# Cross-attention, state-space mixing, self-attention and a sixteen-expert feed-forward block

A Trainium2 kernel in raw Bass, and a series of changes to it. Each change is traced through the code, then its result is given.

The kernel gives each engine one instruction stream, and named semaphores order every hand-over between streams. In the expert stage the sync engine loads weight halves into three rotating `EW` buffers, and the tensor engine works through eight expert pairs: `pair_up` fills banks 4 to 6, the scalar engine applies Gelu, transposed blocks return through banks 3 and 7, and `pair_down` writes 64 main rows per expert to bank `m % 2` and 16 tail rows per expert to bank 2. The scalar engine copies these sums into the double buffers `Y` and `YT`, counts the copies on `y_sb`, and stores pairs 0 to 6 to `yrows` under `st_y0` or `st_y1`. The Pool engine gathers the stored rows into `GA` once those counts are complete. The last pair is not stored; closing matmuls with `OWM` and `OWT` apply it straight from `Y` and `YT`.

## The inputs

The reference program's inputs, by name, type and shape:

~~~text
x: float32 [4, 128, 512]
ctx_768: float32 [4, 2048, 384]
mask_BxS_bf1: bool [4, 128]
mask_BxS2_bf1: bool [4, 2048]
L0_xattn_Wq: float32 [512, 128]
L0_xattn_Wk: float32 [384, 128]
L0_xattn_Wv: float32 [384, 512]
L0_xattn_W_film_in: float32 [512, 1024]
L0_xattn_b_film_in: float32 [1024]
L0_xattn_W_film_out: float32 [512, 1024]
L0_xattn_b_film_out: float32 [1024]
L0_xattn_g_norm_in: float32 [512]
L0_xattn_b_norm_in: float32 [512]
L0_xattn_g_norm_out: float32 [512]
L0_xattn_b_norm_out: float32 [512]
L0_xattn_g_ffn: float32 [512]
L0_xattn_b_ffn: float32 [512]
L0_xattn_W1: float32 [512, 2048]
L0_xattn_b1: float32 [2048]
L0_xattn_W2: float32 [2048, 512]
L0_xattn_b2: float32 [512]
L0_xattn_log_dt: float32 [512]
L0_xattn_A_re: float32 [512, 64]
L0_xattn_A_im: float32 [512, 64]
L0_xattn_C_re: float32 [512, 64]
L0_xattn_C_im: float32 [512, 64]
L0_xattn_D_skip: float32 [512]
L0_xattn_mod_gate: float32 []
L0_attn_Wq: float32 [512, 512]
L0_attn_Wk: float32 [512, 512]
L0_attn_Wv: float32 [512, 512]
L0_attn_Wo: float32 [512, 512]
L0_ffn_gate_w: float32 [16, 512]
L0_ffn_w1: float32 [16, 512, 1024]
L0_ffn_w2: float32 [16, 1024, 512]
~~~

## The kernel

This version passes the check below. Parts that the changes do not touch are left out, as marked.

~~~python
import math
from contextlib import ExitStack
import numpy as np
import concourse.bass as bass
from concourse import mybir
P = 128
B, T, D = 4, 128, 512
G, DV = 2048, 384
XH, DH = 4, 32
TOPK = 32
NCH = 32
NST = 64
HID = 4 * D
NH = 16
E, F, CAP = 16, 1024, 80
KD = D // P
KV = DV // P
GC, GT = G // 512, G // P
NT = B * XH
LA, LB = 8, 16
SCALE = 1.0 / math.sqrt(DH)
EPS = 1e-5
MASKED = -1.0e30
TAKEN = -3.0e38
ROUND = float(1.5 * 2 ** 23)
TWO_PI = 6.283185
NSLOT = E * CAP
NROW = NSLOT + 2 * B * T
NXC = NSLOT // P
NPAIR, ROWS, TAIL = E // 2, 64, CAP - 64
FIRST = 2 * CAP + TAIL
XCH = [1] + [min((2 * CAP * (m + 1) + TAIL - 1) // P + 1, NXC) for m in range(1, NPAIR)] + [NXC]
GRP = [3 + 3 * m + XCH[m] - XCH[0] for m in range(NPAIR + 1)]
UP = [max(2 * m - 1, 0) for m in range(NPAIR)]
DOWN = [min(2 * m + 2, 2 * NPAIR - 1) for m in range(NPAIR)]
NPH, NSC = NT // 2, 5
VECS = ("b2", "g_out", "b_out")
PROJ = [("v", 0), ("v", 1), ("v", 2), ("q", 0), ("k", 0), ("v", 3)] + [(a, u) for u in range(1, 4) for a in "qk"]
PROJ_BANK = [6, 7, 6, 7, 6, 7, 6, 7, 6, 7, 6, 7]
CONST = {}
# ... lines 41 to 46 left out
NCONST = _at
NEAR = CONST["fxa"][0]
def shape_constants():
    c = np.zeros((P, NCONST), np.float32)
    def put(name, a):
        at, w = CONST[name]
        c[:, at:at + w] = a
# ... lines 54 to 85 left out
def sums_until(i):
    return 3 * (i // XH) + max(i % XH, 1)
def build(nc, I, out, xrows, yrows, kdram):
    fp32, bf16, u32, u8 = mybir.dt.float32, mybir.dt.bfloat16, mybir.dt.uint32, mybir.dt.uint8
    ALU, ACT, AX = mybir.AluOpType, mybir.ActivationFunctionType, mybir.AxisListType
    ctx = ExitStack()
    with ctx:
        def sb(name, shape, dt=fp32):
            return ctx.enter_context(nc.sbuf_tensor(name, shape, dt))
        class Sems(dict):
            def __missing__(self, name):
                self[name] = ctx.enter_context(nc.semaphore(name))
                return self[name]
        S_ = Sems()
        X = sb("X", [P, B, D])
        XT = sb("XT", [P, B, D])
        TT = sb("TT", [P, KD, D])
        QT = sb("QT", [P, B * T])
        CST = sb("CST", [P, NCONST])
        KA = sb("KA", [P, D])
        KP = sb("KP", [P, D])
        KB = sb("KB", [P, D])
        WQ = sb("WQ", [P, KD, P])
        WK = sb("WK", [P, KV, P])
        CCT = sb("CCT", [P, KV, B * T])
        CC = sb("CC", [P, DV])
        MU8 = sb("MU8", [P, G], u8)
        MROW = sb("MROW", [P, G], bf16)
        ONEB = sb("ONEB", [P, P], bf16)
        V32 = sb("V32", [P, 4, TOPK])
        FL = sb("FL", [P, 4])
        FQ = sb("FQ", [32, 4])
        SELB = sb("SELB", [P, B], bf16)
        FT = sb("FT", [32, 32])
        FTT = sb("FTT", [32, 32])
        FM = sb("FM", [1, 1], u32)
        EV = sb("EV", [P, TOPK])
        SM = sb("SM", [P, 4, 4])
        BN = sb("BN", [P, B, 6])
        MV = sb("MV", [P, B, 2])
        VE = sb("VE", [P, B])
        RS = sb("RS", [P, B])
        TM8 = sb("TM8", [P, B], u8)
        TM = sb("TM", [P, B])
        MG = sb("MG", [P, 1])
        DSK = sb("DSK", [P, KD])
        B1 = sb("B1", [P, HID // P])
        GFF = sb("GFF", [P, KD])
        BFF = sb("BFF", [P, KD])
# ... lines 135 to 138 left out
        PR = sb("PR", [P, B, E])
# ... lines 140 to 142 left out
        OH = sb("OH", [P, B, 2, E])
        PICK = sb("PICK", [P, B, E], bf16)
        TRIB = sb("TRIB", [P, P], bf16)
        RT = sb("RT", [P, B, E])
        RF = sb("RF", [P, B, E])
        R2 = sb("R2", [P, B, 2])
        SL = sb("SL", [P, B, 2])
        SLU = sb("SLU", [P, B, 2], u32)
        WT2 = sb("WT2", [P, B, 2])
        WS = sb("WS", [P, B, 4])
        EV3 = sb("EV3", [P, 1])
        GWT = sb("GWT", [P, KD, E])
        SCU = sb("SCU", [P, B, 2], u32)
        SC2 = sb("SC2", [P, B, 2])
        OKW = sb("OKW", [P, B, 2])
        LW = sb("LW", [P, B, 2])
        LS = sb("LS", [P, B, 2])
        IDB = sb("IDB", [P, P], bf16)
        CMB = sb("CMB", [P, P], bf16)
        WM = sb("WM", [P, 4, B])
        AR_W = 37888
        AR = sb("AR", [P, AR_W])
# ... lines 165 to 173 left out
        CTX = at(0, GT, DV)
        CXT = [at(6144, KV, 512), at(7680, KV, 512), at(0, KV, 512), at(1536, KV, 512)]
        KT = [at(9216, G), at(11264, G)]
        SC = [at(13312 + 2048 * n, G) for n in range(NSC)]
        W = [at(23552, G), X[:, :, :].rearrange("p b d -> p (b d)")]
        DS = TT[:, :, :].rearrange("p k d -> p (k d)")
        AT = at(25600, GT, P)
        XW = at(25600, G)
        ABC = at(25600, 4, D)
        SA = [at(31744 + 512 * n, D) for n in range(4)] + [CCT[:, n, :] for n in range(3)] \
            + [TT[:, n, :] for n in range(3)] + [at(31744 + 512 * n, D) for n in range(2)]
        ZT = at(27648, LB, P)
        MGN = at(29696, LB, P)
        PM = at(31744, P, LA)
        PW = at(32768, P, LA)
        AL, UT, A1, A2 = (at(33792 + 512 * n, D) for n in range(4))
        ZA = at(35840, P, LA)
        MA = at(36864, P, LA)
        KRAW = QT[:, :].rearrange("p (a b) -> p a b", b=P)
        KTD, DTE, RDEN = KA, KA, KP
        CAND = [KA[:, n * 256:(n + 1) * 256].rearrange("p (a b) -> p a b", b=8) for n in range(2)]
        RD = KP[:, :].rearrange("p (a b) -> p a b", b=LB)
        GRPS = P // 16
        GD = KB[:, :]
        WV = at(11264, KV, D)
        WFI = [at(6144 + 2 * D * k, 2 * D) for k in range(KD)]
        WFO = [at(o, 2 * D) for o in (19456, 20480, 13312, 14336)]
        G_IN, B_IN = at(10240, D), at(10752, D)
        BFI, BFO = at(29696, 2, D), at(30720, 2, D)
        CTT, XL = at(15360, KD, B * T), at(17408, B, D)
        U, US = [at(35840 + 512 * n, D) for n in range(4)], at(35328, D)
        GEL = at(0, HID // P, B * T)
        VEC = {n: at(11264 + 512 * k, D) for k, n in enumerate(VECS)}
        W1 = at(21504, KD, HID)
        W2 = at(29696, HID // P, D)
        WTR = at(21504, 4, KD, D)
        QA, KS, VA = at(29696, KD, B * T), at(31744, KD, B * T), at(33792, B, D)
        PB = at(35840, 4, B * T)
        PBT = at(13824, 4, B * T)
        ARC, AO = at(9728, B * T), at(19456, KD, B * T)
        ZRO = at(5632, D)
        XG = at(15872, NXC, D)
        XET = at(8192, KD, NSLOT + TAIL)
        EW = [at(0, 2, KD * F), at(29696, 2, KD * F), at(21504, 2, KD * F)]
        EW1 = [w.rearrange("p a (k n) -> p a k n", k=KD) for w in EW]
        EW2 = [w.rearrange("p a (k n) -> p a k n", k=F // P) for w in EW]
        GA = at(15872, B, 2, D)
        H, HTL = CCT[:, 0:2, :].rearrange("p a b -> p (a b)"), CCT[:, 2, :]
        HT = TT[:, 0:2, :].rearrange("p a (b c) -> p (a b) c", c=P)
        HTT = TT[:, 2, :].rearrange("p (a b) -> p a b", b=P)
        YT = [TT[:, 3, 0:256], TT[:, 3, 256:512]]
        Y = [XT[:, 0, :], XT[:, 1, :]]
        OWM, OWT = XT[:, 2, :], [XT[:, 3, :], KA[:, :]]
        OHF = at(13824, B, FIRST)
        OHM = KP[:, :].rearrange("p (a b) -> p a b", b=P)
        OHT = [v[:, :].rearrange("p (a b) -> p a b", b=P) for v in (KB, QT)]
        def c(name, rows=P):
            o, w = CONST[name]
            return CST[0:rows, o:o + w]
        ident = c("ident")
        PS = ctx.enter_context(nc.psum_tensor("PS", [P, 8, 512], fp32))
        block = ctx.enter_context(nc.Block())
        class Chain:
            def __init__(self, eng, name):
                self.eng, self.sem, self.n = eng, S_[name], 0
            def __call__(self, ins):
                self.n += 1
                ins.then_inc(self.sem, 1)
                self.eng.wait_ge(self.sem, self.n)
        @block.sync
        def _(eng):
            def load(dst, src, sem):
                eng.dma_start(dst, src).then_inc(S_[sem], 16)
            ctxv = I["ctx"].rearrange("b (j p) d -> b p j d", p=P)
            cxtv = I["ctxT"].rearrange("b (j p) g -> b p j g", p=P)
            def load_ctxT(n):
                b, k = divmod(n, GC)
                load(CXT[n if n < 4 else n % 2], cxtv[b, :, :, k * 512:k * 512 + 512],
                     f"ld_cxt{n if n < 4 else n % 2}")
            def load_ctx(b):
                for k in range(GC):
                    load(CTX[:, 4 * k:4 * k + 4, :], ctxv[b, :, 4 * k:4 * k + 4, :], f"ld_ctx{k}")
# ... lines 256 to 333 left out
            def load_half(s):
                for x in range(2):
                    if s in UP:
                        load(EW1[s % 3][:, x, :, :], w1v[2 * UP.index(s) + x], f"ld_e{s % 3}")
                    else:
                        load(EW2[s % 3][:, x, :, :], w2v[2 * DOWN.index(s) + x], f"ld_e{s % 3}")
# ... lines 340 to 348 left out
            for h in range(NXC // 2):
                lo = max(2 * h, 1)
                load(XG[:, lo:2 * h + 2, :], xgv[:, lo:2 * h + 2, :], f"ld_xg{h}")
            for s in range(3, 2 * NPAIR):
                if s - 3 in UP:
                    eng.wait_ge(S_["m1_ps"], UP.index(s - 3) + 1)
                else:
                    eng.wait_ge(S_["m2_ps"], DOWN.index(s - 3) + 1)
                load_half(s)
            for b in range(B):
# ... lines 359 to 362 left out
        def _(eng):
            link = Chain(eng, "pool_chain")
            def rstd(n, lo=0, hi=B):
                eng.wait_ge(S_["var"], n)
                eng.tensor_tensor(RS[:, lo:hi], VE[:, lo:hi], c("mhalf")[:, lo:hi], ALU.pow).then_inc(S_["rstd"], 1)
            def add_head(i):
# ... lines 369 to 372 left out
                if h == 1:
                    if b:
                        eng.wait_ge(S_["at_ps"], 4 * b)
                    else:
                        eng.wait_ge(S_["q_ps"], 2)
                    for half in (slice(0, G // 2), slice(G // 2, G)):
                        last = eng.tensor_tensor(DS[:, half], W[0][:, half], W[1][:, half], ALU.add)
                    last.then_inc(S_["added"], 1)
                else:
                    eng.wait_ge(S_["added"], sums_until(i) - 1)
                    for half in (slice(0, G // 2), slice(G // 2, G)):
                        last = eng.tensor_tensor(DS[:, half], DS[:, half], W[i % 2][:, half], ALU.add)
                    last.then_inc(S_["added"], 1)
            def fractions(q):
                eng.wait_ge(S_["whole"], q + 1)
                eng.tensor_tensor(ZA, ZA, MA, ALU.subtract).then_inc(S_["frac"], 1)
                for half in (slice(0, LB // 2), slice(LB // 2, LB)):
                    last = eng.tensor_tensor(ZT[:, half, :], ZT[:, half, :], MGN[:, half, :], ALU.subtract)
                last.then_inc(S_["frac"], 1)
# ... lines 392 to 401 left out
            def powers(q):
                eng.wait_ge(S_["swap"], 32 * (q + 1))
                a1, a2 = (v[:, q * P:(q + 1) * P].unsqueeze(2).broadcast_to([P, P, LA]) for v in (A1, A2))
                link(eng.tensor_tensor(PM, PM, a1, ALU.mult))
                link(eng.tensor_tensor(PW, PW, a2, ALU.mult))
                eng.tensor_tensor(PM, PM, PW, ALU.subtract).then_inc(S_["powers"], 1)
            def gains(b):
                eng.wait_ge(S_["xn"], b + 1)
                link(eng.tensor_tensor(XL[:, b, :], XL[:, b, :], G_IN, ALU.mult))
                eng.tensor_tensor(XL[:, b, :], XL[:, b, :], B_IN, ALU.add).then_inc(S_["xlg"], 1)
# ... lines 412 to 482 left out
                rstd(8 + 2 * b, b, b + 1)
                rstd(9 + 2 * b, b, b + 1)
            for b in range(B):
                rstd(16 + b, b, b + 1)
            eng.wait_ge(S_["st_zero"], 16)
            eng.wait_ge(S_["slots"], 1)
            for b in range(B):
                for k in range(2):
                    eng.indirect_dma_start(xrows, bass.IndirectOffsetOnAxis(ap=SCU[:, b, k:k + 1], axis=0),
                                           XL[:, b, :], None).then_inc(S_["st_x"], 16)
            eng.wait_ge(S_["gslots"], 1)
            eng.wait_ge(S_["xg_ps"], NXC - 1)
            eng.wait_ge(S_["st_y0"], 16 * 6 * (NPAIR // 2))
            eng.wait_ge(S_["st_y1"], 16 * 6 * (NPAIR // 2 - 1))
            for b in range(B):
                for k in range(2):
                    eng.indirect_dma_start(GA[:, b, k, :], None, yrows, bass.IndirectOffsetOnAxis(
                        ap=SLU[:, b, k:k + 1], axis=0)).then_inc(S_[f"ld_g{b}"], 16)
        @block.scalar
        def _(eng):
            link = Chain(eng, "act_chain")
            def columns(b, bank, ps, done):
                eng.wait_ge(S_[ps], b + 1)
                eng.activation(TT[:, :, b * T:(b + 1) * T], PS[:, bank, :].rearrange("p (a b) -> p a b", b=T),
                               ACT.Copy).then_inc(S_[done], 1)
            def context_keys(b, chunks):
                for k in chunks:
                    n = GC * b + k
                    eng.wait_ge(S_["kt_ps"], n + 1)
                    if k == 0 and b >= 2:
                        eng.wait_ge(S_["s_ps"], 2 * GC * (b - 1))
                    eng.activation(KT[b % 2][:, k * 512:(k + 1) * 512], PS[:, 4 + n % 2, :], ACT.Copy)\
                       .then_inc(S_["kt_sb"], 1)
            def scores(m, chunks):
                for k in chunks:
                    n = GC * m + k
                    eng.wait_ge(S_["s_ps"], n + 1)
                    for j in range(2):
                        i = 2 * m + j
                        if k == 0 and i >= NSC:
                            eng.wait_ge(S_["masked"], i - NSC + 1)
                        eng.activation(SC[i % NSC][:, k * 512:(k + 1) * 512], PS[:, 2 * (k % 2) + j, :], ACT.Copy)\
                           .then_inc(S_["s_sb"], 1)
            def exponentials(m):
                eng.wait_ge(S_["topk"], m + 1)
                pair = [(i, V32[:, i % 4, :], SM[:, i % 4, :]) for i in (2 * m, 2 * m + 1)]
                for i, v, a in pair:
                    link(eng.activation(a[:, 0:1], v[:, 0:1], ACT.Copy, scale=-SCALE))
                for i, v, a in pair:
                    link(eng.activation(EV[:, :], v, ACT.Exp, bias=a[:, 0:1], scale=SCALE, accum_out=a[:, 1:2]))
# ... lines 533 to 541 left out
            def attended_rows(b, part):
                for k in part:
                    eng.wait_ge(S_["at_ps"], 4 * b + k + 1)
                    if b and k == 0:
                        eng.wait_ge(S_["cc_ps"], b)
                    eng.activation(AT[:, 4 * k:4 * k + 4, :], PS[:, 5 + k % 2, :]
                                   .rearrange("p (a b) -> p a b", b=P), ACT.Copy).then_inc(S_["at_sb"], 1)
            def attended(b):
                eng.wait_ge(S_["cc_ps"], b + 1)
                eng.activation(CC[:, :], PS[:, 6, 0:DV], ACT.Copy, scale=TM[:, b:b + 1]).then_inc(S_["cc_sb"], 1)
                eng.wait_ge(S_["cct_ps"], b + 1)
                eng.activation(CCT[:, :, b * T:(b + 1) * T], PS[:, 6, 0:DV].rearrange("p (a b) -> p a b", b=P),
                               ACT.Copy).then_inc(S_["cct_sb"], 1)
            def lag_turns(q):
                ut = UT[:, q * P:(q + 1) * P]
                if q:
                    eng.wait_ge(S_["g_ps"], q)
                for k in range(LA):
                    eng.activation(ZA[:, :, k], ut, ACT.Identity, bias=c("off1"), scale=float(LB * k))
            def step_turns(q):
                ut = UT[:, q * P:(q + 1) * P]
                for k in range(LB):
                    last = eng.activation(ZT[:, k, :], ut, ACT.Identity, bias=c("off1"), scale=float(k))
                last.then_inc(S_["turn"], 1)
            def powers(q):
# ... lines 567 to 576 left out
                last.then_inc(S_["trig"], 1)
            def text_columns(b, bank):
                eng.wait_ge(S_["tr_ps"], b + 1)
                eng.activation(TT[:, :, b * T:(b + 1) * T], PS[:, bank, :].rearrange("p (a b) -> p a b", b=T),
                               ACT.Copy).then_inc(S_["tr_sb"], 1)
            eng.wait_ge(S_["ld_x"], 16)
            eng.dma_start(DTE[:, :], I["log_dt"].partition_broadcast(P)).then_inc(S_["ld_dt"], 16)
# ... lines 584 to 591 left out
            eng.wait_ge(S_["q_ps"], 1)
            eng.activation(QT[:, 0:T], PS[:, 6, 0:T], ACT.Copy).then_inc(S_["q_sb"], 1)
            eng.wait_ge(S_["ut"], 1)
            lag_turns(0)
# ... lines 596 to 606 left out
            for m in range(NPH + 1):
# ... lines 608 to 628 left out
                else:
# ... lines 630 to 636 left out
                    if m == 0:
                        for b in range(1, B):
                            text_columns(b, (5, 7)[b % 2])
                        eng.wait_ge(S_["q_ps"], 2)
                        eng.activation(QT[:, T:B * T], PS[:, 6, T:B * T], ACT.Copy).then_inc(S_["q_sb"], 1)
                    if m == 2:
                        eng.wait_ge(S_["ld_small"], 16 * 7)
                        link(eng.activation(TM[:, :], TM8[:, :], ACT.Copy))
                    if 2 <= q < 4:
                        attended(q - 2)
# ... lines 647 to 650 left out
            for k in range(KD):
                eng.wait_ge(S_["ct_ps"], k + 1)
                eng.activation(CTT[:, k, 0:3 * T], PS[:, k, 0:3 * T], ACT.Copy, scale=MG[:, 0:1])\
                   .then_inc(S_["ct_sb"], 1)
            eng.wait_ge(S_["ld_bf"], 32)
            for v in (BFI, BFO):
                eng.activation(v[:, 0, :], v[:, 0, :], ACT.Identity, bias=c("one"), scale=MG[:, 0:1])\
                   .then_inc(S_["gate"], 1)
                eng.activation(v[:, 1, :], v[:, 1, :], ACT.Copy, scale=MG[:, 0:1]).then_inc(S_["gate"], 1)
            attended_rows(3, range(4))
            attended(3)
            eng.wait_ge(S_["kt2_ps"], 1)
            eng.activation(KTD[:, :], PS[:, 5, :], ACT.Copy).then_inc(S_["ktd"], 1)
            eng.wait_ge(S_["ct_ps"], KD + 1)
            eng.activation(CTT[:, :, 3 * T:B * T], PS[:, 0, :].rearrange("p (a b) -> p a b", b=T),
                           ACT.Copy, scale=MG[:, 0:1]).then_inc(S_["ct_sb"], 1)
            eng.wait_ge(S_["spec_ps"], 1)
            for dst, bank in ((KA, 4), (KP, 5), (KB, 7)):
                eng.activation(dst[:, :], PS[:, bank, :], ACT.Copy).then_inc(S_["spec"], 1)
            def ffn_columns(b):
                eng.wait_ge(S_["th_ps"], b + 1)
                for k in range(KD):
                    last = eng.activation(TT[:, k, b * T:(b + 1) * T], PS[:, 5, k * P:(k + 1) * P], ACT.Identity,
                                          bias=BFF[:, k:k + 1], scale=GFF[:, k:k + 1])
                last.then_inc(S_["th_sb"], 1)
# ... lines 676 to 684 left out
            def projected(n):
                a, u = PROJ[n]
                dst = {"q": QA, "k": KS, "v": VA}[a]
                eng.wait_ge(S_["qkv_ps"], n + 1)
                eng.activation(dst[:, u, :], PS[:, PROJ_BANK[n], :], ACT.Copy).then_inc(S_["qkv_sb"], 1)
            def exponents(u):
                for j in range(4):
                    eng.wait_ge(S_["a_shift"], 4 * u + j + 1)
                    eng.activation(PB[:, j, :], PB[:, j, :], ACT.Exp, scale=SCALE).then_inc(S_["a_exp"], 1)
            def row_reciprocals(u):
                eng.wait_ge(S_["av_ps"], u + 1)
                if u:
                    eng.wait_ge(S_["ao_sb"], u)
                link(eng.activation(ARC, PS[:, 7, :], ACT.Ln))
                eng.activation(ARC, ARC, ACT.Exp, scale=-1.0).then_inc(S_["a_rec"], 1)
            def weights(u, part):
                for j in part:
                    eng.wait_ge(S_["pt_ps"], 4 * u + j + 1)
                    if u and j == 0:
                        eng.wait_ge(S_["av_ps"], u)
                    eng.activation(PBT[:, j, :], PS[:, 4 + j % 2, :], ACT.Copy).then_inc(S_["pt_sb"], 1)
            for n in range(3):
                projected(n)
# ... lines 708 to 733 left out
            for j in range(2):
                eng.wait_ge(S_["first_ps"], j + 1)
                eng.activation(XET[:, 2 * j:2 * j + 2, 0:FIRST], PS[:, j, 0:2 * FIRST]
                               .rearrange("p (a b) -> p a b", b=FIRST), ACT.Copy).then_inc(S_["first_sb"], 1)
            def pair_gelu(m):
                eng.wait_ge(S_["m1_ps"], m + 1)
                if m:
                    eng.wait_ge(S_["ht_ps"], 3 * m)
                eng.activation(H[:, 0:512], PS[:, 4, :], ACT.Gelu).then_inc(S_["h_sb"], 1)
                eng.activation(H[:, 512:1024], PS[:, 5, :], ACT.Gelu).then_inc(S_["h_sb"], 1)
                eng.activation(HTL, PS[:, 6, :], ACT.Gelu).then_inc(S_["h_sb"], 1)
            pair_gelu(0)
            for m in range(NPAIR):
                if m + 1 < NPAIR:
                    pair_gelu(m + 1)
                y, yt, st = Y[m % 2], YT[m % 2], f"st_y{m % 2}"
                eng.wait_ge(S_["m2_ps"], m + 1)
                if m >= 2:
                    eng.wait_ge(S_[st], 16 * 6 * (m // 2))
                eng.activation(y, PS[:, m % 2, :], ACT.Copy).then_inc(S_["y_sb"], 1)
                eng.activation(yt, PS[:, 2, 0:256], ACT.Copy).then_inc(S_["y_sb"], 1)
                if m + 1 < NPAIR:
                    eng.wait_ge(S_["y_sb"], 2 * (m + 1))
                    for x in range(2):
                        r = (2 * m + x) * CAP
                        eng.dma_start(yrows[r:r + ROWS, :], y[ROWS * x:ROWS * x + ROWS, :]).then_inc(S_[st], 16)
                        for n in range(2):
                            q = ROWS * x + 32 * n
                            eng.dma_start(yrows[r + ROWS:r + CAP, 256 * n:256 * n + 256], yt[q:q + TAIL, :])\
                               .then_inc(S_[st], 16)
        @block.vector
        def _(eng):
            link = Chain(eng, "dve_chain")
            exact_link = Chain(eng, "exact_chain")
            count = [0]
            def stats(src, b):
                count[0] += 1
                link(eng.bn_stats(out=BN[:, b, :], in_=src[:, b, :]))
                link(eng.bn_aggr(out=MV[:, b, :], in_=BN[:, b, :]))
                eng.tensor_scalar(VE[:, b:b + 1], MV[:, b, 1:2], EPS, None, ALU.add).then_inc(S_["var"], 1)
                return count[0]
            def normal(src, b, n, gain=None, bias=None, done=None):
                eng.wait_ge(S_["rstd"], n)
                last = eng.tensor_scalar(XL[:, b, :], src[:, b, :], MV[:, b, 0:1], RS[:, b:b + 1],
                                         ALU.subtract, ALU.mult)
# ... lines 779 to 798 left out
            def chunk_maxima(i):
                s, per = SC[i % NSC], 512 * NCH // G
                for k in range(GC):
                    eng.wait_ge(S_["s_sb"], 2 * (GC * (i // 2) + k) + i % 2 + 1)
                    for n in range(per * k, per * (k + 1)):
                        last = eng.max(CAND[0][:, n, :], s[:, n * G // NCH:(n + 1) * G // NCH])
                link(last)
# ... lines 806 to 836 left out
            def masked(i):
                eng.wait_ge(S_["e_done"], i + 1)
                eng.scalar_tensor_tensor(out=W[i % 2], in0=SC[i % NSC], in1=W[i % 2],
                                         scalar=V32[:, i % 4, TOPK - 1:TOPK],
                                         op0=ALU.is_ge, op1=ALU.mult).then_inc(S_["masked"], 1)
            def whole(q):
                eng.wait_ge(S_["turn"], q + 1)
                link(eng.tensor_scalar(MA, ZA, ROUND, -ROUND, ALU.add, ALU.add))
                eng.tensor_scalar(MGN, ZT, ROUND, -ROUND, ALU.add, ALU.add).then_inc(S_["whole"], 1)
            def diagonal(q):
                eng.wait_ge(S_["g_ps"], q + 1)
                m = c("diag").unsqueeze(1).broadcast_to([P, P, 4])
                link(eng.tensor_tensor(GD.rearrange("p (a b) -> p a b", b=4),
                                       PS[:, 7, :].rearrange("p (a b) -> p a b", b=4), m, ALU.mult))
                eng.reduce_sum(RD[:, GRPS * q:GRPS * (q + 1), :],
                               GD.rearrange("p (a b c) -> p a b c", b=LB, c=4), AX.X).then_inc(S_["diag"], 1)
# ... lines 853 to 918 left out
            def last_powers():
                eng.wait_ge(S_["swap"], 32 * 4)
                a1, a2 = (v[:, 3 * P:4 * P].unsqueeze(2).broadcast_to([P, P, LA]) for v in (A1, A2))
                link(tt(PM, PM, a1, mul))
                link(tt(PW, PW, a2, mul))
                tt(PM, PM, PW, sub).then_inc(S_["powers"], 1)
# ... lines 925 to 988 left out
            for b in range(B):
# ... lines 990 to 992 left out
                if b >= 2:
                    r = slice(0, 3) if b == 2 else slice(3, B)
                    n = r.stop - r.start
                    link(eng.tensor_copy(I8F[:, r, :], I8[:, r, 0:2]))
# ... lines 997 to 1002 left out
            link(eng.scalar_tensor_tensor(out=RT[:, :, :], in0=PS[:, 6, 0:B * E].rearrange("p (a b) -> p a b", b=E),
                                          scalar=1.0, in1=PICK[:, :, :], op0=add, op1=mul))
            for x, lo, w in ((0, 0, CAP), (1, CAP, CAP), (2, 2 * CAP, TAIL)):
                tt(OHF[:, :, lo:lo + w], c("slot")[:, 1:w + 1].unsqueeze(1).broadcast_to([P, B, w]),
                   RT[:, :, x:x + 1].broadcast_to([P, B, w]), ALU.is_equal).then_inc(S_["ohf"], 1)
            for k in range(2):
                link(tt(RF[:, :, :], RT[:, :, :], OH[:, :, k, :], mul))
                link(eng.reduce_sum(R2[:, :, k], RF[:, :, :], AX.X))
            link(ts(OKW[:, :, :], R2[:, :, :], float(CAP + 1), None, ALU.is_lt))
            spare = c("spare").rearrange("p (a b) -> p a b", b=2)
            link(eng.scalar_tensor_tensor(out=SL[:, :, :], in0=I8F[:, :, :], scalar=float(CAP), in1=R2[:, :, :],
                                          op0=mul, op1=add))
            link(eng.scalar_tensor_tensor(out=SC2[:, :, :], in0=SL[:, :, :], scalar=-1.0, in1=spare, op0=add, op1=sub))
            link(tt(SC2[:, :, :], SC2[:, :, :], OKW[:, :, :], mul))
            link(tt(SC2[:, :, :], SC2[:, :, :], spare, add))
            eng.tensor_copy(SCU[:, :, :], SC2[:, :, :]).then_inc(S_["slots"], 1)
            link(ts(SL[:, :, :], SL[:, :, :], -1.0, float(NSLOT - 2 * CAP - 1), add, ALU.min))
            eng.tensor_copy(SLU[:, :, :], SL[:, :, :]).then_inc(S_["gslots"], 1)
            link(tt(WS[:, :, 0], V8[:, :, 0], V8[:, :, 1], add))
# ... lines 1022 to 1032 left out
            for b in range(B):
                for x in range(2):
                    rank, w = RT[:, b, E - 2 + x:E - 1 + x], LS[:, b, x:x + 1]
                    link(ts(OHM[:, b, ROWS * x:ROWS * x + ROWS], c("slot")[:, 1:ROWS + 1], rank, w, ALU.is_equal, mul))
                    for n in range(2):
                        q = ROWS * x + 32 * n
# ... lines 1039 to 1041 left out
            def row_columns(n, g):
                lo = max(n * P, FIRST)
                eng.wait_ge(S_["xg_ps"], n)
                eng.tensor_copy(XET[:, :, lo:(n + 1) * P], PS[:, (3, 7)[g % 2], :]
                                .rearrange("p (a b) -> p a b", b=P)[:, :, lo - n * P:P]).then_inc(S_["tg_sb"], 1)
# ... lines 1047 to 1066 left out
        def _(eng):
            mm = eng.matmul
            def tr(dst, src, rows=P, **kw):
                return eng.transpose(dst, src, c("ident", rows)[:, 0:rows])
            def text_columns(b, bank):
                eng.wait_ge(S_["xt"], b + 1)
                for k in range(KD):
                    last = tr(PS[:, bank, k * P:(k + 1) * P], XT[:, b, k * P:(k + 1) * P])
                last.then_inc(S_["tr_ps"], 1)
            def queries(lo, hi):
                eng.wait_ge(S_["tr_sb"], hi)
                for k in range(KD):
                    last = mm(PS[:, 6, lo * T:hi * T], WQ[:, k, :], TT[:, k, lo * T:hi * T],
                              start=k == 0, stop=k == KD - 1)
                last.then_inc(S_["q_ps"], 1)
            def columns(b, bank, xl, done):
                eng.wait_ge(S_["xl"], xl + b + 1)
                for k in range(KD):
                    last = tr(PS[:, bank, k * P:(k + 1) * P], XL[:, b, k * P:(k + 1) * P])
                last.then_inc(S_[done], 1)
# ... lines 1087 to 1126 left out
            def context_rows(b):
                eng.wait_ge(S_["at_sb"], 4 * (b + 1))
                for g in range(GT):
                    if g % 4 == 0:
                        eng.wait_ge(S_[f"ld_ctx{g // 4}"], 16 * (b + 1))
                    last = mm(PS[:, 6, 0:DV], AT[:, g, :], CTX[:, g, :], start=g == 0, stop=g == GT - 1)
                last.then_inc(S_["cc_ps"], 1)
            def attended(b):
                eng.wait_ge(S_["cc_sb"], b + 1)
                for k in range(KV):
                    last = tr(PS[:, 6, k * P:(k + 1) * P], CC[:, k * P:(k + 1) * P])
                last.then_inc(S_["cct_ps"], 1)
# ... lines 1139 to 1162 left out
            for m in range(NPH + 1):
# ... lines 1164 to 1174 left out
                else:
# ... lines 1176 to 1189 left out
                    if 1 <= q < 4:
                        lags(q - 1)
            def film(b, w, bank, sem):
                for j in range(2):
                    for k in range(KD):
                        last = mm(PS[:, bank + j, :], CTT[:, k, b * T:(b + 1) * T], w[k][:, j * D:(j + 1) * D],
                                  start=k == 0, stop=k == KD - 1)
                last.then_inc(S_[sem], 1)
            def film_in(b):
                if b:
                    eng.wait_ge(S_["x2"], b)
                eng.wait_ge(S_["ct_sb"], KD if b < 1 else KD + 1)
                film(b, WFI, 0, "fi_ps")
            def film_out(b):
                eng.wait_ge(S_["x3"], b)
                film(b, WFO, 6, "fo_ps")
            def transform(b):
                eng.wait_ge(S_["x2"], b + 1)
                eng.wait_ge(S_["yf"], b)
                for n, m in enumerate(("fxa", "fxb")):
                    last = mm(PS[:, 2 + n, :], c(m), XL[:, b, :], start=True, stop=True)
                last.then_inc(S_["xf_ps"], 1)
            def inverse(b):
                eng.wait_ge(S_["yf"], b + 1)
                eng.wait_ge(S_["x3"], b)
                mm(PS[:, 4, :], c("ga"), U[0], start=True, stop=False)
                mm(PS[:, 4, :], c("gb"), U[2], start=False, stop=True).then_inc(S_["y_ps"], 1)
            eng.wait_ge(S_["ld_wv"], 16)
            eng.wait_ge(S_["cct_sb"], 3)
# ... lines 1219 to 1242 left out
            eng.wait_ge(S_["ktd"], 1)
            for m, bank in (("fxa", 4), ("fkp", 5), ("fkb", 7)):
                last = mm(PS[:, bank, :], c(m), KTD[:, :], start=True, stop=True)
            last.then_inc(S_["spec_ps"], 1)
            film_in(1)
# ... lines 1248 to 1260 left out
            def up(f, lo, hi):
                for k in range(KD):
                    last = mm(PS[:, f % 8, lo * T:hi * T], W1[:, k, f * P:(f + 1) * P], TT[:, k, lo * T:hi * T],
                              start=k == 0, stop=k == KD - 1)
                return last
# ... lines 1266 to 1309 left out
            def block_scores(u):
                eng.wait_ge(S_["qkv_sb"], 5 if u == 0 else 6 + 2 * u)
                for j in range(4):
                    if u:
                        eng.wait_ge(S_["a_shift"], 4 * u - 3 + j)
                    mm(PS[:, j, :].rearrange("p (a b) -> p a b", b=T), IDB[:, :],
                       CMB[:, :].unsqueeze(1).broadcast_to([P, B, T]), start=True, stop=False)
                for b in range(B):
                    t = slice(b * T, (b + 1) * T)
                    for j in range(4):
                        r = slice(DH * j, DH * j + DH)
                        last = mm(PS[:, j, t], QA[r, u, t], KS[r, u, t], start=False, stop=b == B - 1)
                        if b == B - 1:
                            last.then_inc(S_["as_ps"], 1)
# ... lines 1324 to 1332 left out
            def output(b, ks):
                t = slice(b * T, (b + 1) * T)
                if ks[0] == 0:
                    eng.wait_ge(S_["a_shift"], 13 + b)
# ... lines 1337 to 1340 left out
            def block_values(u):
# ... lines 1342 to 1345 left out
                for b in range(B):
                    t = slice(b * T, (b + 1) * T)
                    for j in range(4):
                        r, h = slice(DH * j, DH * j + DH), 4 * u + j
                        mm(PS[r, 6, t], VA[:, b, DH * h:DH * h + DH], PBT[:, j, t], start=True, stop=True)
                for j in range(4):
                    r = slice(DH * j, DH * j + DH)
                    last = mm(PS[r, 7, :], c("ones")[:, 0:DH], PBT[:, j, :], start=True, stop=True)
                last.then_inc(S_["av_ps"], 1)
            eng.wait_ge(S_["maskb"], 3)
# ... lines 1356 to 1383 left out
            def gate(b):
                eng.wait_ge(S_["tm_sb"], b + 1)
                for k in range(KD):
                    last = mm(PS[:, 6 + b // 3, b % 3 * E:(b % 3 + 1) * E], TT[:, k, b * T:(b + 1) * T], GWT[:, k, :],
                              start=k == 0, stop=k == KD - 1)
                return last
# ... lines 1390 to 1402 left out
            def row_columns(n, g):
                eng.wait_ge(S_[f"ld_xg{n // 2}"], 16)
                if g >= 2:
                    eng.wait_ge(S_["tg_sb"], g - 1)
                for k in range(KD):
                    last = tr(PS[:, (3, 7)[g % 2], k * P:(k + 1) * P], XG[:, n, k * P:(k + 1) * P])
                last.then_inc(S_["xg_ps"], 1)
            def pair_up(m):
                w, a, s = EW1[UP[m] % 3], 2 * m * CAP, UP[m]
                eng.wait_ge(S_[f"ld_e{s % 3}"], 32 * (s // 3 + 1))
                if m:
                    eng.wait_ge(S_["tg_sb"], GRP[m] - 3)
                    eng.wait_ge(S_["h_sb"], 3 * m)
                else:
                    eng.wait_ge(S_["first_sb"], 2)
                for j in range(2):
                    for k in range(KD):
                        for q in range(4):
                            x, at_ = q // 2, a + CAP * (q // 2) + 32 * (q % 2)
                            mm(PS[32 * q:32 * q + 32, 4 + j, :], XET[:, k, at_:at_ + 32],
                               w[:, x, k, 512 * j:512 * j + 512], start=k == 0, stop=k == KD - 1)
                for k in range(KD):
                    for q in range(4):
                        x, j, at_ = q // 2, q % 2, a + CAP * (q // 2) + ROWS
                        last = mm(PS[32 * q:32 * q + 32, 6, :], XET[:, k, at_:at_ + 32],
                                  w[:, x, k, 512 * j:512 * j + 512], start=k == 0, stop=k == KD - 1)
                last.then_inc(S_["m1_ps"], 1)
            def pair_down(m):
                w, s = EW2[DOWN[m] % 3], DOWN[m]
                eng.wait_ge(S_[f"ld_e{s % 3}"], 32 * (s // 3 + 1))
                eng.wait_ge(S_["tg_sb"], GRP[m + 1])
                if m:
                    eng.wait_ge(S_["y_sb"], 2 * m)
                for f in range(F // P):
                    for q in range(4):
                        mm(PS[32 * q:32 * q + 32, m % 2, :], HT[:, f, 32 * q:32 * q + 32], w[:, q // 2, f, :],
                           start=f == 0, stop=f == F // P - 1)
                for f in range(F // P):
                    for q in range(4):
                        x, n = q // 2, q % 2
                        at_ = ROWS * x + 32 * (f // 4)
                        last = mm(PS[32 * q:32 * q + 32, 2, 0:256], HTT[:, f % 4, at_:at_ + 32],
                                  w[:, x, f, 256 * n:256 * n + 256], start=f == 0, stop=f == F // P - 1)
                last.then_inc(S_["m2_ps"], 1)
            eng.wait_ge(S_["ohf"], 3)
            for j in range(2):
                for x in range(2):
                    k = 2 * j + x
                    for b in range(B):
                        last = mm(PS[:, j, x * FIRST:(x + 1) * FIRST], XL[:, b, k * P:(k + 1) * P], OHF[:, b, :],
                                  start=b == 0, stop=b == B - 1)
                last.then_inc(S_["first_ps"], 1)
            pair_up(0)
            eng.wait_ge(S_["ohl"], 1)
            for n, src in enumerate((OHM, OHT[0], OHT[1])):
                if n == 2:
                    eng.wait_ge(S_["tg_sb"], 1)
                for b in range(B):
                    last = tr(PS[:, (3, 7)[n % 2], b * P:(b + 1) * P], src[:, b, :])
                last.then_inc(S_["ow_ps"], 1)
            for m in range(NPAIR):
                for n in range(XCH[m], XCH[m + 1]):
                    row_columns(n, GRP[m] + n - XCH[m])
                eng.wait_ge(S_["h_sb"], 3 * (m + 1))
                for j in range(3):
                    g = GRP[m + 1] - 3 + j
                    eng.wait_ge(S_["tg_sb"], g - 1)
                    for f in range(4):
                        src = H[:, (4 * j + f) * P:(4 * j + f + 1) * P] if j < 2 else HTL[:, f * P:(f + 1) * P]
                        last = tr(PS[:, (3, 7)[g % 2], f * P:(f + 1) * P], src)
                    last.then_inc(S_["ht_ps"], 1)
                if m + 1 < NPAIR:
                    pair_up(m + 1)
                pair_down(m)
            eng.wait_ge(S_["y_sb"], 2 * NPAIR)
            for b in range(B):
                t, bank = slice(b * T, (b + 1) * T), (4, 5, 3, 7)[b]
                mm(PS[:, bank, :], OWM[:, t], Y[(NPAIR - 1) % 2], start=True, stop=False)
                mm(PS[:, bank, 0:256], OWT[0][:, t], YT[(NPAIR - 1) % 2], start=False, stop=False)
                mm(PS[:, bank, 256:512], OWT[1][:, t], YT[(NPAIR - 1) % 2], start=False, stop=True)\
                    .then_inc(S_["last_ps"], 1)
_ARGS = {"x": "x", "ctx": "ctx_768", "ctxT": "ctx_768", "mask_x": "mask_BxS_bf1", "mask_ctx": "mask_BxS2_bf1",
         "Wq": "L0_xattn_Wq", "Wk": "L0_xattn_Wk", "Wv": "L0_xattn_Wv", "W_film_in": "L0_xattn_W_film_in",
         "b_film_in": "L0_xattn_b_film_in", "W_film_out": "L0_xattn_W_film_out",
         "b_film_out": "L0_xattn_b_film_out", "g_in": "L0_xattn_g_norm_in", "b_in": "L0_xattn_b_norm_in",
         "g_out": "L0_xattn_g_norm_out", "b_out": "L0_xattn_b_norm_out", "g_ffn": "L0_xattn_g_ffn",
         "b_ffn": "L0_xattn_b_ffn", "W1": "L0_xattn_W1", "b1": "L0_xattn_b1", "W2": "L0_xattn_W2",
         "b2": "L0_xattn_b2", "log_dt": "L0_xattn_log_dt", "A_re": "L0_xattn_A_re", "A_im": "L0_xattn_A_im",
         "C_re": "L0_xattn_C_re", "C_im": "L0_xattn_C_im", "D_skip": "L0_xattn_D_skip",
         "mod_gate": "L0_xattn_mod_gate", "Aq": "L0_attn_Wq", "Ak": "L0_attn_Wk", "Av": "L0_attn_Wv",
         "Ao": "L0_attn_Wo", "gate_w": "L0_ffn_gate_w", "w1": "L0_ffn_w1", "w2": "L0_ffn_w2"}
def kernel(**inputs):
    import numpy as _np
    import concourse.bacc as _bacc
    from concourse import mybir as _mybir
    from concourse.bass_utils import run_bass_kernel_spmd as _run
    nc = _bacc.Bacc("TRN2", target_bir_lowering=False, num_devices=1)
    arrays, aps = {}, {}
    for name, arg in _ARGS.items():
# ... lines 1502 to 1514 left out
        aps[name] = nc.dram_tensor(f"in_{name}", a.shape, _mybir.dt.from_np(a.dtype), kind="ExternalInput").ap()
    arrays["in_consts"] = shape_constants()
    aps["consts"] = nc.dram_tensor("in_consts", (P, NCONST), _mybir.dt.float32, kind="ExternalInput").ap()
    out = nc.dram_tensor("out", (B, T, D), _mybir.dt.float32, kind="ExternalOutput").ap()
    xrows = nc.dram_tensor("token_rows", (NROW, D), _mybir.dt.float32, kind="Internal").ap()
    yrows = nc.dram_tensor("expert_rows", (NSLOT - 2 * CAP, D), _mybir.dt.float32, kind="Internal").ap()
    kdram = nc.dram_tensor("s4d_kernel", (D, LA * LB), _mybir.dt.float32, kind="Internal").ap()
    build(nc, aps, out, xrows, yrows, kdram)
    r = _run(nc, [arrays], core_ids=[0])
    return r.results[0]["out"]
~~~

## The check

Each version is built for the chip and then run in the instruction-level simulator with its race detector on. The run must end, and the outputs must be finite and agree with the reference within bounds. A version can fail by a data race (a PSUM bank conflict among them), a semaphore race, a deadlock, NaN or inf, wrong values, a read of memory that it has not written, or a refusal by the build. The simulator fills memory that was never written with NaN and refuses most reads of bytes that still belong to an earlier tile.

## Change 1, to the kernel above

~~~diff
--- before.py
+++ after.py
@@ -747,20 +747,25 @@
                 if m + 1 < NPAIR:
                     pair_gelu(m + 1)
                 y, yt, st = Y[m % 2], YT[m % 2], f"st_y{m % 2}"
-                eng.wait_ge(S_["m2_ps"], m + 1)
+                eng.wait_ge(S_["mt_ps"], m + 1)
                 if m >= 2:
                     eng.wait_ge(S_[st], 16 * 6 * (m // 2))
-                eng.activation(y, PS[:, m % 2, :], ACT.Copy).then_inc(S_["y_sb"], 1)
                 eng.activation(yt, PS[:, 2, 0:256], ACT.Copy).then_inc(S_["y_sb"], 1)
                 if m + 1 < NPAIR:
-                    eng.wait_ge(S_["y_sb"], 2 * (m + 1))
+                    eng.wait_ge(S_["y_sb"], 2 * m + 1)
+                    for x in range(2):
+                        r = (2 * m + x) * CAP + ROWS
+                        for n in range(2):
+                            q = ROWS * x + 32 * n
+                            eng.dma_start(yrows[r:r + TAIL, 256 * n:256 * n + 256], yt[q:q + TAIL, :])\
+                               .then_inc(S_[st], 16)
+                eng.wait_ge(S_["m2_ps"], m + 1)
+                eng.activation(y, PS[:, m % 2, :], ACT.Copy).then_inc(S_["y_sb"], 1)
+                if m + 1 < NPAIR:
+                    eng.wait_ge(S_["y_sb"], 2 * m + 2)
                     for x in range(2):
                         r = (2 * m + x) * CAP
                         eng.dma_start(yrows[r:r + ROWS, :], y[ROWS * x:ROWS * x + ROWS, :]).then_inc(S_[st], 16)
-                        for n in range(2):
-                            q = ROWS * x + 32 * n
-                            eng.dma_start(yrows[r + ROWS:r + CAP, 256 * n:256 * n + 256], yt[q:q + TAIL, :])\
-                               .then_inc(S_[st], 16)
         @block.vector
         def _(eng):
             link = Chain(eng, "dve_chain")
@@ -1435,14 +1440,15 @@
                     eng.wait_ge(S_["y_sb"], 2 * m)
                 for f in range(F // P):
                     for q in range(4):
-                        mm(PS[32 * q:32 * q + 32, m % 2, :], HT[:, f, 32 * q:32 * q + 32], w[:, q // 2, f, :],
-                           start=f == 0, stop=f == F // P - 1)
-                for f in range(F // P):
-                    for q in range(4):
                         x, n = q // 2, q % 2
                         at_ = ROWS * x + 32 * (f // 4)
                         last = mm(PS[32 * q:32 * q + 32, 2, 0:256], HTT[:, f % 4, at_:at_ + 32],
                                   w[:, x, f, 256 * n:256 * n + 256], start=f == 0, stop=f == F // P - 1)
+                last.then_inc(S_["mt_ps"], 1)
+                for f in range(F // P):
+                    for q in range(4):
+                        last = mm(PS[32 * q:32 * q + 32, m % 2, :], HT[:, f, 32 * q:32 * q + 32], w[:, q // 2, f, :],
+                                  start=f == 0, stop=f == F // P - 1)
                 last.then_inc(S_["m2_ps"], 1)
             eng.wait_ge(S_["ohf"], 3)
             for j in range(2):
~~~

In `pair_down` the tail product into bank 2 now runs first and signals `mt_ps`, and the scalar engine copies and stores `yt` before it waits on `m2_ps` for `y`. Two things are to be checked: whether each `y_sb` threshold, in its new order, covers the copy its waiter depends on, and whether the `st_y0` and `st_y1` waits still cover every store before `y` or `yt` is overwritten.

On the scalar engine each pair raises `y_sb` twice: the `yt` copy to `2 * m + 1`, then the `y` copy to `2 * m + 2`. The queue is first in, first out, so the tail stores waiting for `2 * m + 1` find `yt` written, and the row stores waiting for `2 * m + 2` find `y` written. `pair_down(m)` still waits for `2 * m`, which covers pair m-1's read of bank 2 and pair m-2's read of bank `m % 2`. Each copy also has its own producer: `mt_ps` sits on the last tail matmul, `m2_ps` on the last `HT` matmul.

Each stored pair issues four tail stores and two row stores on one semaphore, 6 * 16 = 96. Before either copy, pair m waits for `16 * 6 * (m // 2)`, the full count of all earlier pairs of its parity. The gathers wait for 384 from pairs 0, 2, 4, 6 and 288 from pairs 1, 3, 5; pair 7 stores nothing. Every threshold is a complete count, so no store is outstanding when its source is overwritten.

Verdict: it passes the check.

Result: the version passed the check.

## Change 2, on top of change 1

~~~diff
--- before.py
+++ after.py
@@ -1480,12 +1480,15 @@
                 if m + 1 < NPAIR:
                     pair_up(m + 1)
                 pair_down(m)
+            bank = (4, 5, 3, 7)
+            eng.wait_ge(S_["y_sb"], 2 * NPAIR - 1)
+            for b in range(B):
+                for n in range(2):
+                    mm(PS[:, bank[b], 256 * n:256 * n + 256], OWT[n][:, b * T:(b + 1) * T], YT[(NPAIR - 1) % 2],
+                       start=n == 0, stop=False)
             eng.wait_ge(S_["y_sb"], 2 * NPAIR)
             for b in range(B):
-                t, bank = slice(b * T, (b + 1) * T), (4, 5, 3, 7)[b]
-                mm(PS[:, bank, :], OWM[:, t], Y[(NPAIR - 1) % 2], start=True, stop=False)
-                mm(PS[:, bank, 0:256], OWT[0][:, t], YT[(NPAIR - 1) % 2], start=False, stop=False)
-                mm(PS[:, bank, 256:512], OWT[1][:, t], YT[(NPAIR - 1) % 2], start=False, stop=True)\
+                mm(PS[:, bank[b], :], OWM[:, b * T:(b + 1) * T], Y[(NPAIR - 1) % 2], start=False, stop=True)\
                     .then_inc(S_["last_ps"], 1)
 _ARGS = {"x": "x", "ctx": "ctx_768", "ctxT": "ctx_768", "mask_x": "mask_BxS_bf1", "mask_ctx": "mask_BxS2_bf1",
          "Wq": "L0_xattn_Wq", "Wk": "L0_xattn_Wk", "Wv": "L0_xattn_Wv", "W_film_in": "L0_xattn_W_film_in",
~~~

The closing products now run the two `OWT` halves first, after `y_sb` reaches `2 * NPAIR - 1`, and add the `OWM` product last. Two things are to be checked: whether that `y_sb` value guarantees that the last pair's `YT` is written, and whether one `start` on columns 0 to 255 leaves all 512 columns of each bank holding the right sum.

`NPAIR` is 8, so the first wait is for `y_sb` at 15. Pairs 0 to 6 add 14 increments, and in the version it starts from pair 7 copies `yt` before `y` on the scalar engine's in-order queue. The fifteenth increment belongs to the copy into `YT[1]`, which is what the `OWT` matmuls read; `Y[1]` is read only after the wait for 16. The banks are free too: the last trip waited for `h_sb` at 24 (banks 4 and 5), and `pair_down(7)` for `tg_sb` at `GRP[8]` = 36 (banks 3 and 7).

Each bank receives three matmuls over all 128 partitions. The n = 0 matmul has `start` and writes columns 0 to 255; the Trainium skill's page "PSUM — Partial Sum Buffer" states that this clears the written bits of the whole 2 KiB bank in those quadrants. The n = 1 matmul finds columns 256 to 511 clear and overwrites them. The `OWM` matmul finds all 512 set and adds, so both halves hold both products.

Verdict: it passes the check.

Result: the version passed the check.

## Change 3, on top of change 2

~~~diff
--- before.py
+++ after.py
@@ -495,6 +495,8 @@
             eng.wait_ge(S_["st_y0"], 16 * 6 * (NPAIR // 2))
             eng.wait_ge(S_["st_y1"], 16 * 6 * (NPAIR // 2 - 1))
             for b in range(B):
+                if b == B // 2:
+                    eng.wait_ge(S_["m2_ps"], NPAIR)
                 for k in range(2):
                     eng.indirect_dma_start(GA[:, b, k, :], None, yrows, bass.IndirectOffsetOnAxis(
                         ap=SLU[:, b, k:k + 1], axis=0)).then_inc(S_[f"ld_g{b}"], 16)
@@ -1482,10 +1484,11 @@
                 pair_down(m)
             bank = (4, 5, 3, 7)
             eng.wait_ge(S_["y_sb"], 2 * NPAIR - 1)
-            for b in range(B):
-                for n in range(2):
-                    mm(PS[:, bank[b], 256 * n:256 * n + 256], OWT[n][:, b * T:(b + 1) * T], YT[(NPAIR - 1) % 2],
-                       start=n == 0, stop=False)
+            for s in range(B):
+                for q in range(4):
+                    b, n, r = (q + s) % B, q % 2, slice(32 * q, 32 * q + 32)
+                    mm(PS[:, bank[b], 256 * n:256 * n + 256], OWT[n][r, b * T:(b + 1) * T],
+                       YT[(NPAIR - 1) % 2][r, :], start=s == 0, stop=False)
             eng.wait_ge(S_["y_sb"], 2 * NPAIR)
             for b in range(B):
                 mm(PS[:, bank[b], :], OWM[:, b * T:(b + 1) * T], Y[(NPAIR - 1) % 2], start=False, stop=True)\
~~~

The closing `OWT` products are split into 32-row matmuls rotated over four banks, and the gathers into `GA` wait for the last `m2_ps` halfway through. Two things are to be checked: whether the row slices and `start` flags give each bank half every nonzero `OWT` contribution exactly once, and whether the last `m2_ps` can arrive without anything that depends on the later gathers.

Slice q covers rows 32q to 32q + 31, and `n` is q % 2. The tail stores read `yt[q:q + TAIL, :]` with `q = ROWS * x + 32 * n`, so even blocks belong to columns 0 to 255 and odd blocks to 256 to 511. Over s = 0 to 3, bank index b receives q = (b - s) % 4: each slice once, with `start` on the first alone. The sums are complete only if the four matmuls of a bank are ordered.

At s = 0, q = 1 a matmul writes bank 5 from rows 32 to 63. At s = 1, q = 0 another writes bank 5 from rows 0 to 31, with two matmuls into banks 3 and 7 between them and no wait. The Trainium skill's page "PSUM — Partial Sum Buffer" states that different row tiles cannot access one bank at the same time and that software must synchronise them. This pair is unordered.

The gathers' wait is harmless: `pair_down(7)` waits for weights, `tg_sb` and `y_sb`, not for `ld_g`. The fault is in bank 5.

Verdict: it fails with a data race.

Result: the version failed with a data race.

~~~text
PsumBankConflict: PSUM bank conflict (core 0): PE WRITE(PS) and the earlier PE WRITE(PS) both use PSUM bank 5, partitions 0-31, and nothing orders them: the earlier instruction is PE instruction #2135 and engine PE is only synchronized with PE instructions through #2101. PSUM collision: two Tensor Engine matmuls from different row tiles (stationary operands at SBUF partitions 32 and 0, tiling mode 32x128) write the same PSUM bank quadrant (partitions 0-127 and 0-127) without ordering. The PE array runs different row tiles of one tiling mode concurrently; on trn2 this is NRT error 1004 (PSUM_COLLISION) at 4 or more fp32 columns per matmul and silently wrong sums at 1-2 columns. Order the two with a semaphore wait, or put them on different banks. (neuron-cc's scheduler fences such pairs, in a pass concourse does not run; Tile serializes the accesses to each PSUM bank.)
[cut]
~~~

## Change 4, on top of change 2

~~~diff
--- before.py
+++ after.py
@@ -766,6 +766,10 @@
                     for x in range(2):
                         r = (2 * m + x) * CAP
                         eng.dma_start(yrows[r:r + ROWS, :], y[ROWS * x:ROWS * x + ROWS, :]).then_inc(S_[st], 16)
+                        for n in range(2):
+                            q = ROWS * x + 32 * n
+                            eng.dma_start(yrows[r + ROWS:r + CAP, 256 * n:256 * n + 256], yt[q:q + TAIL, :])\
+                               .then_inc(S_[st], 16)
         @block.vector
         def _(eng):
             link = Chain(eng, "dve_chain")
~~~

After the stores of `y`, the scalar engine now also issues the four tail stores of `yt`, which it already issued before the `m2_ps` wait. Two things are to be checked: whether the waits at multiples of `16 * 6` on `st_y0` and `st_y1` cover all earlier stores, and whether every store reading `yt` has finished before `yt` is overwritten.

For each stored pair the scalar engine now issues four tail stores, two row stores and the same four tail stores again, 10 * 16 = 160 on its semaphore. Before pair 2 the wait is for 96, and the gathers wait for 384 where pairs 0, 2, 4, 6 add 640. The thresholds do not cover all earlier stores.

With that short count, pair 2 overwrites `YT[0]` while stores of pair 0 can still be reading it. A fault comes sooner, inside pair 0. With x = 0 and n = 0 the first block sends `yt[0:16]` to `yrows[64:80, 0:256]` once `y_sb` is 1. The added block writes the same rows and columns once `y_sb` is 2, and nothing between them waits on `st_y0`.

Both go out on the scalar engine's queue, where, as the Trainium skill's page "DMA: Bandwidth & Descriptors" states, a later data descriptor may finish its write first. These writes to `yrows` are unordered. Their values are equal, so this pair alone would not harm a chip; the short count at pair 2 can.

Verdict: it fails with a data race.

Result: the version failed with a data race.

~~~text
RaceCondition: Single-core race (core 0)
WRITE(expert_rows) without proper synchronization with prior op WRITE(expert_rows) that updates st_y0 to 16, but this WRITE only waited on st_y0 >= 0. Both are SDMA packets (numbered per (queue, engine) ring, over the whole run, in the order their producers registered them): prior is packets on HWDGE queue of Activation (qActDynamicHW) engines 0,1,2,3,4,5,6,7,8,9,10,11,12,13,14,15 (#5 on engine 0); current is packets on HWDGE queue of Activation (qActDynamicHW) engines 0,1,2,3,4,5,6,7,8,9,10,11,12,13,14,15 (#10 on engine 0): same ring (engine 0), but no packet from #5 up to (not including) #10 [cut]
[cut]
~~~

## Change 5, on top of change 1

~~~diff
--- before.py
+++ after.py
@@ -495,6 +495,8 @@
             eng.wait_ge(S_["st_y0"], 16 * 6 * (NPAIR // 2))
             eng.wait_ge(S_["st_y1"], 16 * 6 * (NPAIR // 2 - 1))
             for b in range(B):
+                if b == B // 2:
+                    eng.wait_ge(S_["m2_ps"], NPAIR)
                 for k in range(2):
                     eng.indirect_dma_start(GA[:, b, k, :], None, yrows, bass.IndirectOffsetOnAxis(
                         ap=SLU[:, b, k:k + 1], axis=0)).then_inc(S_[f"ld_g{b}"], 16)
@@ -766,6 +768,10 @@
                     for x in range(2):
                         r = (2 * m + x) * CAP
                         eng.dma_start(yrows[r:r + ROWS, :], y[ROWS * x:ROWS * x + ROWS, :]).then_inc(S_[st], 16)
+                        for n in range(2):
+                            q = ROWS * x + 32 * n
+                            eng.dma_start(yrows[r + ROWS:r + CAP, 256 * n:256 * n + 256], yt[q:q + TAIL, :])\
+                               .then_inc(S_[st], 16)
         @block.vector
         def _(eng):
             link = Chain(eng, "dve_chain")
@@ -1444,11 +1450,6 @@
                         at_ = ROWS * x + 32 * (f // 4)
                         last = mm(PS[32 * q:32 * q + 32, 2, 0:256], HTT[:, f % 4, at_:at_ + 32],
                                   w[:, x, f, 256 * n:256 * n + 256], start=f == 0, stop=f == F // P - 1)
-                last.then_inc(S_["mt_ps"], 1)
-                for f in range(F // P):
-                    for q in range(4):
-                        last = mm(PS[32 * q:32 * q + 32, m % 2, :], HT[:, f, 32 * q:32 * q + 32], w[:, q // 2, f, :],
-                                  start=f == 0, stop=f == F // P - 1)
                 last.then_inc(S_["m2_ps"], 1)
             eng.wait_ge(S_["ohf"], 3)
             for j in range(2):
~~~

The `HT` product and the `mt_ps` signal leave `pair_down`, tail stores are added after those of `y`, and the later gathers wait on `m2_ps`. Two things are to be checked: whether each scalar-engine wait on `mt_ps` has an increment that satisfies it, and whether bank `m % 2` holds the pair's product when `y` is copied from it.

In the scalar loop pair m waits for `mt_ps` at `m + 1` before either copy. The diff removes `last.then_inc(S_["mt_ps"], 1)`, the line that raised it in the version it starts from; the last tail matmul now raises `m2_ps` alone. At m = 0 the wait asks for 1 and the count stays 0, so `y_sb` also stays 0.

The tensor engine gets through `pair_down(0)` and `pair_up(2)`, because `pair_gelu(1)` was issued ahead of that wait. `pair_down(1)` then needs `y_sb` at 2 and stops, with `m2_ps` at 1. The sync engine needs `m2_ps` at 2 before `load_half(7)`. Pool needs `xg_ps` at 9, with chunks 1 to 3 transposed, and does not reach its new `m2_ps` wait. Every stream is stuck behind `mt_ps`.

Bank `m % 2` is a second fault: without the `HT` product, pair 0's `y` would copy the `first_ps` sums left in bank 0. The added stores also make ten per pair against thresholds of six. Both lie behind the same wait, so the deadlock comes first.

Verdict: it deadlocks.

Result: the version deadlocked.

~~~text
DeadlockException: Deadlock detected!
simulate(): machine quiescent with 53 timeline(s) still parked — deadlock:
  core 0 I-1349: parked on SemWait { wait: SyncWait { sync_type: semaphore, id: 234, ant_name: Some("mt_ps"), wait_mode: sem_ge_imm, wait_value: Some(1), wait_reg: None }, receive_overhead_ns: 8 }
  core 0 I-1351: parked on DeviceAcquire { device: Engine { engine: Activation, component: WAIT_STAGE }, role: OTHER, parts: DeviceParts { mask: 65535, mode: 0 } }
  core 0 I-187: parked on SemWait { wait: SyncWait { sync_type: semaphore, id: 156, ant_name: Some("m2_ps"), wait_mode: sem_ge_imm, wait_value: Some(2), wait_reg: None }, receive_overhead_ns: 0 }
[cut]
~~~
